# Schedule of the Pool engine's weight-cast DMAs around the first attention layer's row scaling

A Trainium2 kernel in raw Bass, reviewed for correctness before it was run.

## The reference

~~~python
import numpy as np
import jax
import jax.numpy as jnp
def _softmax(x, axis=-1):
    return jax.nn.softmax(x, axis=axis)
def _gelu(x):
    return jax.nn.gelu(x, approximate=True)
def _silu(x):
    return jax.nn.silu(x)
def _sigmoid(x):
    return jax.nn.sigmoid(x)
def _layernorm(x, axis=-1, eps=1e-05):
    m = jnp.mean(x, axis=axis, keepdims=True)
    v = jnp.var(x, axis=axis, keepdims=True)
    return (x - m) / jnp.sqrt(v + eps)
def _scatter_add(tgt, idx, src, axis=0):
    return tgt.at[idx].add(src)
def _segment_sum(src, seg, n):
    return jax.ops.segment_sum(src, seg, n)
kernel_name = 'mk_gnn_resnorm_d4_gnn_r8_18636d'
def setup_inputs(seed: int=0):
    np.random.seed(seed)
    _w = jnp.asarray
    def _rec_inputs():
        import jax
        import jax.numpy as jnp
        _gk = jax.random.key(seed)
        x = -0.0005207 + 1.001 * jax.random.normal(jax.random.fold_in(_gk, 1), (512, 512), jnp.float32)
        _s = jax.random.randint(jax.random.fold_in(_gk, 2), (4096,), 0, 512, jnp.int32)
        _d = jax.random.randint(jax.random.fold_in(_gk, 3), (4096,), 0, 512, jnp.int32)
        _loop = jnp.arange(512, dtype=jnp.int32)
        src = jnp.concatenate([_s, _d, _loop])
        dst = jnp.concatenate([_d, _s, _loop])
        _o = jnp.argsort(dst, stable=True)
        src = src[_o]
        dst = dst[_o]
        edge_type_4 = jax.random.randint(jax.random.fold_in(_gk, 13), (8704,), 0, 4, jnp.int32)
        edge_weight = jax.random.uniform(jax.random.fold_in(_gk, 14), (8704,), jnp.float32, 0.0, 0.999996)
        return (x, src, dst, edge_type_4, edge_weight)
    x, src, dst, edge_type_4, edge_weight = _rec_inputs()
    def _L0_gnn_setup():
        import jax, jax.numpy as jnp
        import numpy as np
        EMBED_DIM = 512
        NUM_HEADS = 8
        HEAD_DIM = EMBED_DIM // NUM_HEADS
        N = 512
        E = 16384
        EPS = 1e-05
        NEG = -1000000000.0
        def layer_norm(x, g, b):
            mu = jnp.mean(x, axis=-1, keepdims=True)
            var = jnp.mean(jnp.square(x - mu), axis=-1, keepdims=True)
            return (x - mu) * jax.lax.rsqrt(var + EPS) * g + b
        key = jax.random.key(seed)
        ks = jax.random.split(key, 12)
        D = EMBED_DIM
        s = 1.0 / np.sqrt(D)
        return {'x': jax.random.normal(ks[0], (N, D), jnp.float32), 'edge_index': jax.random.randint(ks[1], (2, E), 0, N, jnp.int64), 'edge_weight': jax.random.uniform(ks[2], (E,), jnp.float32), 'Wqkv': jax.random.normal(ks[3], (3 * D, D), jnp.float32) * s, 'bqkv': jnp.zeros((3 * D,), jnp.float32), 'Wo': jax.random.normal(ks[4], (D, D), jnp.float32) * s, 'bo': jnp.zeros((D,), jnp.float32), 'W1': jax.random.normal(ks[5], (D, D), jnp.float32) * s, 'b1': jnp.zeros((D,), jnp.float32), 'g1': jnp.ones((D,), jnp.float32), 'beta1': jnp.zeros((D,), jnp.float32), 'g2': jnp.ones((D,), jnp.float32), 'beta2': jnp.zeros((D,), jnp.float32)}
    _L0_gnn_all = _L0_gnn_setup()
    _L0_gnn_in = {k: v for k, v in _L0_gnn_all.items() if k in ('Wqkv', 'bqkv', 'Wo', 'bo', 'W1', 'b1', 'g1', 'beta1', 'g2', 'beta2')}
    del _L0_gnn_all
    def _L1_gnn_setup():
        import jax, jax.numpy as jnp
        import numpy as np
        N_NODES = 1250
        N_EDGES = 20000
        D_IN = 512
        D_OUT = 512
        key = jax.random.key(seed)
        k1, k2, k3 = jax.random.split(key, 3)
        x = jax.random.normal(k1, (N_NODES, D_IN), dtype=jnp.float32)
        W = jax.random.normal(k2, (D_IN, D_OUT), dtype=jnp.float32) * (1.0 / np.sqrt(D_IN))
        b = jnp.zeros((D_OUT,), dtype=jnp.float32)
        edge_index = jax.random.randint(k3, (2, N_EDGES), 0, N_NODES, dtype=jnp.int32)
        return {'x': x, 'W': W, 'b': b, 'edge_index': edge_index}
    _L1_gnn_all = _L1_gnn_setup()
    _L1_gnn_in = {k: v for k, v in _L1_gnn_all.items() if k in ('W', 'b')}
    del _L1_gnn_all
    def _L2_gnn_setup():
        import jax, jax.numpy as jnp
        import numpy as np
        N = 1250
        E = 20000
        DIM = 512
        R = 4
        EPS = 1e-05
        def layer_norm(h, w, b):
            mu = jnp.mean(h, axis=-1, keepdims=True)
            var = jnp.mean((h - mu) ** 2, axis=-1, keepdims=True)
            return (h - mu) * jax.lax.rsqrt(var + EPS) * w + b
        key = jax.random.key(seed)
        ks = jax.random.split(key, 12)
        s = 0.02
        inp = {'x': jax.random.normal(ks[0], (N, DIM), dtype=jnp.float32), 'edge_index': jax.random.randint(ks[1], (2, E), 0, N, dtype=jnp.int64), 'edge_type': jax.random.randint(ks[2], (E,), 0, R, dtype=jnp.int64), 'self_W': jax.random.normal(ks[3], (DIM, DIM), dtype=jnp.float32) * s, 'self_b': jnp.zeros((DIM,), dtype=jnp.float32), 'rel_W': jax.random.normal(ks[4], (R, DIM, DIM), dtype=jnp.float32) * s, 'rel_b': jnp.zeros((R, DIM), dtype=jnp.float32), 'ln1_w': jnp.ones((DIM,), dtype=jnp.float32), 'ln1_b': jnp.zeros((DIM,), dtype=jnp.float32), 'W1': jax.random.normal(ks[5], (DIM, 2 * DIM), dtype=jnp.float32) * s, 'b1': jnp.zeros((2 * DIM,), dtype=jnp.float32), 'W2': jax.random.normal(ks[6], (2 * DIM, DIM), dtype=jnp.float32) * s, 'b2': jnp.zeros((DIM,), dtype=jnp.float32), 'ln2_w': jnp.ones((DIM,), dtype=jnp.float32), 'ln2_b': jnp.zeros((DIM,), dtype=jnp.float32)}
        return inp
    _L2_gnn_all = _L2_gnn_setup()
    _L2_gnn_in = {k: v for k, v in _L2_gnn_all.items() if k in ('self_W', 'self_b', 'rel_W', 'rel_b', 'ln1_w', 'ln1_b', 'W1', 'b1', 'W2', 'b2', 'ln2_w', 'ln2_b')}
    del _L2_gnn_all
    def _L3_gnn_setup():
        import jax, jax.numpy as jnp
        import numpy as np
        N, E, DM, H, DFF = (2500, 80000, 512, 8, 256)
        DK = DM // H
        def _layernorm(x, g, b, eps=1e-05):
            mu = jnp.mean(x, axis=-1, keepdims=True)
            var = jnp.mean(jnp.square(x - mu), axis=-1, keepdims=True)
            return (x - mu) * jax.lax.rsqrt(var + eps) * g + b
        key = jax.random.key(seed)
        ks = jax.random.split(key, 12)
        s = 0.02
        h = jax.random.normal(ks[0], (N, DM), dtype=jnp.float32)
        src = jax.random.randint(ks[1], (E,), 0, N, dtype=jnp.int32)
        dst = jnp.sort(jax.random.randint(ks[2], (E,), 0, N, dtype=jnp.int32))
        return {'h': h, 'src': src, 'dst': dst, 'Wq': jax.random.normal(ks[3], (DM, DM), dtype=jnp.float32) * s, 'Wk': jax.random.normal(ks[4], (DM, DM), dtype=jnp.float32) * s, 'Wv': jax.random.normal(ks[5], (DM, DM), dtype=jnp.float32) * s, 'Wo': jax.random.normal(ks[6], (DM, DM), dtype=jnp.float32) * s, 'ln1_g': jnp.ones((DM,), jnp.float32), 'ln1_b': jnp.zeros((DM,), jnp.float32), 'ln2_g': jnp.ones((DM,), jnp.float32), 'ln2_b': jnp.zeros((DM,), jnp.float32), 'W1': jax.random.normal(ks[7], (DM, DFF), dtype=jnp.float32) * s, 'b1': jnp.zeros((DFF,), jnp.float32), 'W2': jax.random.normal(ks[8], (DFF, DM), dtype=jnp.float32) * s, 'b2': jnp.zeros((DM,), jnp.float32)}
    _L3_gnn_all = _L3_gnn_setup()
    _L3_gnn_in = {k: v for k, v in _L3_gnn_all.items() if k in ('Wq', 'Wk', 'Wv', 'Wo', 'ln1_g', 'ln1_b', 'ln2_g', 'ln2_b', 'W1', 'b1', 'W2', 'b2')}
    del _L3_gnn_all
    return {'x': x, 'src': src, 'dst': dst, 'edge_type_4': edge_type_4, 'edge_weight': edge_weight, 'L0_gnn_Wqkv': _L0_gnn_in['Wqkv'], 'L0_gnn_bqkv': _L0_gnn_in['bqkv'], 'L0_gnn_Wo': _L0_gnn_in['Wo'], 'L0_gnn_bo': _L0_gnn_in['bo'], 'L0_gnn_W1': _L0_gnn_in['W1'], 'L0_gnn_b1': _L0_gnn_in['b1'], 'L0_gnn_g1': _L0_gnn_in['g1'], 'L0_gnn_beta1': _L0_gnn_in['beta1'], 'L0_gnn_g2': _L0_gnn_in['g2'], 'L0_gnn_beta2': _L0_gnn_in['beta2'], 'L1_gnn_W': _L1_gnn_in['W'], 'L1_gnn_b': _L1_gnn_in['b'], 'L2_gnn_self_W': _L2_gnn_in['self_W'], 'L2_gnn_self_b': _L2_gnn_in['self_b'], 'L2_gnn_rel_W': _L2_gnn_in['rel_W'], 'L2_gnn_rel_b': _L2_gnn_in['rel_b'], 'L2_gnn_ln1_w': _L2_gnn_in['ln1_w'], 'L2_gnn_ln1_b': _L2_gnn_in['ln1_b'], 'L2_gnn_W1': _L2_gnn_in['W1'], 'L2_gnn_b1': _L2_gnn_in['b1'], 'L2_gnn_W2': _L2_gnn_in['W2'], 'L2_gnn_b2': _L2_gnn_in['b2'], 'L2_gnn_ln2_w': _L2_gnn_in['ln2_w'], 'L2_gnn_ln2_b': _L2_gnn_in['ln2_b'], 'L3_gnn_Wq': _L3_gnn_in['Wq'], 'L3_gnn_Wk': _L3_gnn_in['Wk'], 'L3_gnn_Wv': _L3_gnn_in['Wv'], 'L3_gnn_Wo': _L3_gnn_in['Wo'], 'L3_gnn_ln1_g': _L3_gnn_in['ln1_g'], 'L3_gnn_ln1_b': _L3_gnn_in['ln1_b'], 'L3_gnn_ln2_g': _L3_gnn_in['ln2_g'], 'L3_gnn_ln2_b': _L3_gnn_in['ln2_b'], 'L3_gnn_W1': _L3_gnn_in['W1'], 'L3_gnn_b1': _L3_gnn_in['b1'], 'L3_gnn_W2': _L3_gnn_in['W2'], 'L3_gnn_b2': _L3_gnn_in['b2']}
def reference(x, src, dst, edge_type_4, edge_weight, L0_gnn_Wqkv, L0_gnn_bqkv, L0_gnn_Wo, L0_gnn_bo, L0_gnn_W1, L0_gnn_b1, L0_gnn_g1, L0_gnn_beta1, L0_gnn_g2, L0_gnn_beta2, L1_gnn_W, L1_gnn_b, L2_gnn_self_W, L2_gnn_self_b, L2_gnn_rel_W, L2_gnn_rel_b, L2_gnn_ln1_w, L2_gnn_ln1_b, L2_gnn_W1, L2_gnn_b1, L2_gnn_W2, L2_gnn_b2, L2_gnn_ln2_w, L2_gnn_ln2_b, L3_gnn_Wq, L3_gnn_Wk, L3_gnn_Wv, L3_gnn_Wo, L3_gnn_ln1_g, L3_gnn_ln1_b, L3_gnn_ln2_g, L3_gnn_ln2_b, L3_gnn_W1, L3_gnn_b1, L3_gnn_W2, L3_gnn_b2):
    import jax
    import jax.numpy as jnp
    def _L0_gnn_ref(x, edge_index, edge_weight, Wqkv, bqkv, Wo, bo, W1, b1, g1, beta1, g2, beta2):
        import jax, jax.numpy as jnp
        import numpy as np
        EMBED_DIM = 512
        NUM_HEADS = 8
        HEAD_DIM = EMBED_DIM // NUM_HEADS
        N = 512
        E = 16384
        EPS = 1e-05
        NEG = -1000000000.0
        def layer_norm(x, g, b):
            mu = jnp.mean(x, axis=-1, keepdims=True)
            var = jnp.mean(jnp.square(x - mu), axis=-1, keepdims=True)
            return (x - mu) * jax.lax.rsqrt(var + EPS) * g + b
        n = x.shape[0]
        src, dst = (edge_index[0], edge_index[1])
        diag = jnp.arange(n)
        bias = jnp.full((n, n), NEG, dtype=x.dtype)
        bias = bias.at[diag, diag].set(0.0)
        bias = bias.at[dst, src].set(edge_weight.astype(x.dtype))
        qkv = x @ Wqkv.T + bqkv
        q, k, v = jnp.split(qkv, 3, axis=-1)
        q = q.reshape(n, NUM_HEADS, HEAD_DIM).transpose(1, 0, 2)
        k = k.reshape(n, NUM_HEADS, HEAD_DIM).transpose(1, 0, 2)
        v = v.reshape(n, NUM_HEADS, HEAD_DIM).transpose(1, 0, 2)
        scores = jnp.einsum('hnd,hmd->hnm', q, k) / np.sqrt(HEAD_DIM)
        scores = scores + bias[None, :, :]
        attn = jax.nn.softmax(scores, axis=-1)
        out = jnp.einsum('hnm,hmd->hnd', attn, v)
        out = out.transpose(1, 0, 2).reshape(n, EMBED_DIM)
        attn_out = out @ Wo.T + bo
        h = layer_norm(x + attn_out, g1, beta1)
        h = layer_norm(h + (h @ W1.T + b1), g2, beta2)
        return h
    def _L1_gnn_ref(x, W, b, edge_index):
        import jax, jax.numpy as jnp
        import numpy as np
        N_NODES = 1250
        N_EDGES = 20000
        D_IN = 512
        D_OUT = 512
        N = x.shape[0]
        self_loops = jnp.arange(N, dtype=edge_index.dtype)
        src = jnp.concatenate([edge_index[0], self_loops])
        dst = jnp.concatenate([edge_index[1], self_loops])
        ones = jnp.ones(src.shape[0], dtype=x.dtype)
        deg = jax.ops.segment_sum(ones, dst, num_segments=N)
        dinv_sqrt = jnp.where(deg > 0, jax.lax.rsqrt(deg), 0.0)
        norm = dinv_sqrt[src] * dinv_sqrt[dst]
        h = x @ W
        msgs = h[src] * norm[:, None]
        agg = jax.ops.segment_sum(msgs, dst, num_segments=N)
        return jax.nn.relu(agg + b)
    def _L2_gnn_ref(x, edge_index, edge_type, self_W, self_b, rel_W, rel_b, ln1_w, ln1_b, W1, b1, W2, b2, ln2_w, ln2_b):
        import jax, jax.numpy as jnp
        import numpy as np
        N = 1250
        E = 20000
        DIM = 512
        R = 4
        EPS = 1e-05
        def layer_norm(h, w, b):
            mu = jnp.mean(h, axis=-1, keepdims=True)
            var = jnp.mean((h - mu) ** 2, axis=-1, keepdims=True)
            return (h - mu) * jax.lax.rsqrt(var + EPS) * w + b
        n = x.shape[0]
        src, dst = (edge_index[0], edge_index[1])
        h_all = jnp.einsum('nd,rdf->nrf', x, rel_W) + rel_b
        msg = h_all[src, edge_type]
        agg = jax.ops.segment_sum(msg, dst, num_segments=n)
        deg = jax.ops.segment_sum(jnp.ones_like(dst, dtype=x.dtype), dst, num_segments=n)
        agg = agg / jnp.maximum(deg, 1.0)[:, None]
        h = x @ self_W + self_b + agg
        x1 = layer_norm(x + h, ln1_w, ln1_b)
        f = jax.nn.gelu(x1 @ W1 + b1, approximate=False) @ W2 + b2
        out = layer_norm(x1 + f, ln2_w, ln2_b)
        return out
    def _L3_gnn_ref(h, src, dst, Wq, Wk, Wv, Wo, ln1_g, ln1_b, ln2_g, ln2_b, W1, b1, W2, b2):
        import jax, jax.numpy as jnp
        import numpy as np
        N, E, DM, H, DFF = (2500, 80000, 512, 8, 256)
        DK = DM // H
        def _layernorm(x, g, b, eps=1e-05):
            mu = jnp.mean(x, axis=-1, keepdims=True)
            var = jnp.mean(jnp.square(x - mu), axis=-1, keepdims=True)
            return (x - mu) * jax.lax.rsqrt(var + eps) * g + b
        n = h.shape[0]
        q = (h @ Wq).reshape(n, H, DK)
        k = (h @ Wk).reshape(n, H, DK)
        v = (h @ Wv).reshape(n, H, DK)
        e = jnp.einsum('ehd,ehd->eh', k[src], q[dst]) / np.sqrt(DK).astype(np.float32)
        m = jax.ops.segment_max(e, dst, num_segments=n)
        ex = jnp.exp(e - m[dst])
        z = jax.ops.segment_sum(ex, dst, num_segments=n)
        attn = ex / z[dst]
        a = jax.ops.segment_sum(attn[:, :, None] * v[src], dst, num_segments=n)
        a = a.reshape(n, DM)
        o = a @ Wo
        x = _layernorm(h + o, ln1_g, ln1_b)
        f = jax.nn.relu(x @ W1 + b1) @ W2 + b2
        return _layernorm(x + f, ln2_g, ln2_b)
    edge_index = jnp.stack([src, dst])
    x = _layernorm(x + _L0_gnn_ref(x, edge_index, edge_weight, L0_gnn_Wqkv, L0_gnn_bqkv, L0_gnn_Wo, L0_gnn_bo, L0_gnn_W1, L0_gnn_b1, L0_gnn_g1, L0_gnn_beta1, L0_gnn_g2, L0_gnn_beta2), axis=-1)
    x = _layernorm(x + _L1_gnn_ref(x, L1_gnn_W, L1_gnn_b, edge_index), axis=-1)
    x = _layernorm(x + _L2_gnn_ref(x, edge_index, edge_type_4, L2_gnn_self_W, L2_gnn_self_b, L2_gnn_rel_W, L2_gnn_rel_b, L2_gnn_ln1_w, L2_gnn_ln1_b, L2_gnn_W1, L2_gnn_b1, L2_gnn_W2, L2_gnn_b2, L2_gnn_ln2_w, L2_gnn_ln2_b), axis=-1)
    x = _layernorm(x + _L3_gnn_ref(x, src, dst, L3_gnn_Wq, L3_gnn_Wk, L3_gnn_Wv, L3_gnn_Wo, L3_gnn_ln1_g, L3_gnn_ln1_b, L3_gnn_ln2_g, L3_gnn_ln2_b, L3_gnn_W1, L3_gnn_b1, L3_gnn_W2, L3_gnn_b2), axis=-1)
    return x
_drawn_inputs = setup_inputs
def setup_inputs(seed=0):
    import zlib
    import numpy as np
    out = dict(_drawn_inputs(seed))
    spreads = {'L0_gnn_bqkv': (0.0, 0.1),
     'L0_gnn_bo': (0.0, 0.1),
     'L0_gnn_b1': (0.0, 0.1),
     'L0_gnn_g1': (1.0, 0.2),
     'L0_gnn_beta1': (0.0, 0.1),
     'L0_gnn_g2': (1.0, 0.2),
     'L0_gnn_beta2': (0.0, 0.1),
     'L1_gnn_b': (0.0, 0.1),
     'L2_gnn_self_b': (0.0, 0.1),
     'L2_gnn_rel_b': (0.0, 0.318),
     'L2_gnn_ln1_w': (1.0, 0.2),
     'L2_gnn_ln1_b': (0.0, 0.1),
     'L2_gnn_b1': (0.0, 0.432),
     'L2_gnn_b2': (0.0, 0.1),
     'L2_gnn_ln2_w': (1.0, 0.2),
     'L2_gnn_ln2_b': (0.0, 0.1),
     'L3_gnn_ln1_g': (1.0, 0.2),
     'L3_gnn_ln1_b': (0.0, 0.1),
     'L3_gnn_ln2_g': (1.0, 0.2),
     'L3_gnn_ln2_b': (0.0, 0.1),
     'L3_gnn_b1': (0.0, 0.739),
     'L3_gnn_b2': (0.0, 0.1)}
    factors = {'L3_gnn_Wq': 8.0, 'L3_gnn_Wk': 8.0}
    for name, (base, spread) in spreads.items():
        noise = np.random.default_rng([zlib.crc32(name.encode()), seed]).standard_normal(out[name].shape)
        drawn = base * np.exp(spread * noise) if base else spread * noise
        out[name] = jnp.asarray(drawn.astype(out[name].dtype))
    for name, factor in factors.items():
        out[name] = (out[name] * factor).astype(out[name].dtype)
    return out
~~~

## The kernel before

This version failed with a semaphore race:

~~~text
SemaphoreRace: Pool (I-635) waits for semaphore $128 cast1 >= 16, which can be met by Pool (I-617) (incremented it to 16) and also by Pool (I-619) (incremented it to 32): on hardware the wait may pass after either.
~~~

Parts that the change does not touch are left out, as marked.

~~~python
from contextlib import ExitStack
import numpy as np
import concourse.bass as bass
from concourse import mybir
F32, F32R = mybir.dt.float32, mybir.dt.float32r
F16, BF16 = mybir.dt.float16, mybir.dt.bfloat16
I32, U32, I16 = mybir.dt.int32, mybir.dt.uint32, mybir.dt.int16
ALU = mybir.AluOpType
ACT = mybir.ActivationFunctionType
AX_X = mybir.AxisListType.X
P = 128
N = 512
D = 512
T = N // P
K = D // P
E = 8704
CHUNKS = E // P
WINDOW = 3
GROUP = 4
CELLS = N * N
HEADS = 8
HD = D // HEADS
ITEMS = HEADS * T
RING = 4
TBLOCKS = CHUNKS // RING
CBLOCKS = (8, 9)
FIRST_PLACED = 2
BASE = 4736.0
MIDDLE = 2304.0
ROUND = 12582912.0
MASK = 1e9
OUT_OF_RANGE = float(2 ** 20)
EPS = 1e-5
WSLOTS = 3
SP = 6
# ... lines 36 to 38 left out
WEIGHTS = ([("w0_q", K, D), ("w0_k", K, D), ("w0_v", K, D), ("w0_o", K, D), ("w0_1", K, D), ("w1", K, D), ("w2_self", K, D)]
# ... lines 40 to 42 left out
W = {name: n for n, (name, _, _) in enumerate(WEIGHTS)}
QUARTERS = [(n, k) for n, (name, ks, _) in enumerate(WEIGHTS) for k in range(ks) if name != "w0_k"]
# ... lines 45 to 92 left out
PLAN = psum_plan()
LOWS_AT = {**{6 + 4 * f: (0, [f]) for f in range(K)}, **{22 + 8 * f: (2, [f]) for f in range(K)}}
PAIR = 2 * T
BATCHES = ITEMS // 4
# ... lines 97 to 99 left out
W_LAST = {"w0_q": ("q0", 3), "w0_k": ("k0", 3), "w0_v": ("v0", 3), "w0_o": ("o0", 3), "w0_1": ("f0", 3), "w1": ("g1", 3),
          "w2_self": ("self2", 3), **{f"w2_rel{r}": ("msg", r, 3) for r in range(4)}, "w2_1a": ("hid2", 3), "w2_1b": ("hid2", 7), "w2_2a": ("f2", 3), "w2_2b": ("f2", 3),
          "w3_q": ("q3", 3), "w3_k": ("k3", 3), "w3_v": ("v3", 3), "w3_o": ("o3", 3), "w3_1": ("hid3", 3), "w3_2": ("f3", 3)}
def build(nc, x0, x0t, edges, edge_rows, edge_w, weights, rows_of, cols_of, rel_b, ident_d, iota_d, later_d, out):
    keys_dram = nc.dram_tensor("edge_keys", (1, E), F32, kind="Internal").ap()
    bias_dram = nc.dram_tensor("edge_bias", (CELLS, 1), F32, kind="Internal").ap()
    by_tile = lambda d: d.rearrange("(i p n) o -> p i (n o)", i=T, p=P)
    with ExitStack() as ctx:
        def sb(name, shape, dt):
            return ctx.enter_context(nc.sbuf_tensor(name, shape, dt))
        def region(*phases):
            made = {}
            for phase in phases[:-1]:
                with ExitStack() as c:
                    for name, shape, dt in phase:
                        made[name] = c.enter_context(nc.sbuf_tensor(name, shape, dt))
# ... lines 116 to 118 left out
        def sem(name):
            return ctx.enter_context(nc.semaphore(name))
        bank = [ctx.enter_context(nc.psum_tensor(f"bank{b}", [P, 512], F32)) for b in range(8)]
        ident = sb("ident", [P, P], F32)
        early = region([("iota", [P, 2 * N], F16)], [("call_b", [P, 2, N], I16)])
        iota = early["iota"]
        ident_r = sb("ident_r", [P, P], F32R)
        const = sb("const", [P, 4], F32)
        ef = sb("ef", [P, 3, CHUNKS], F32)
        ew = sb("ew", [P, CHUNKS], F32)
        ewn = sb("ewn", [P, CHUNKS], F32)
        key = sb("key", [P, CHUNKS], F32)
        dup = sb("dup", [P, CHUNKS], F32)
        digit = sb("digit", [P, CHUNKS], F32)
        pair_dst = sb("pair_dst", [P, CHUNKS], F32)
        cell_at = sb("cell_at", [P, CHUNKS], U32)
        cols = sb("cols", [P, 18], F32)
        total_z = sb("total_z", [P, 40], F32)
        neg = sb("neg", [P, 40], F32)
        square = sb("square", [P, 40], F32)
        shift = sb("shift", [P, 40], F32)
        std = sb("std", [P, 40], F32)
        rstd = sb("rstd", [P, 40], F32)
        peak = sb("peak", [P, 2 * ITEMS], F32)
        total = sb("total", [P, 2 * ITEMS], F32)
        scale = sb("scale", [P, 2 * ITEMS], F32)
        deg = sb("deg", [P, 6, T], F32)
        masks = sb("masks", [P, 4, P], F32R)
        wh = [sb(f"wh{s}", [P, K, D], F32R) for s in range(WSLOTS)]
        wl = [sb(f"wl{s}", [P, K, D], F32R) for s in range(WSLOTS)]
        wraw = sb("wraw", [P, 3, D], F32)
        nbias = sb("nbias", [P, T, N], F32)
        xh = region([("keyb", [P, E + (WINDOW - 1) * P], F32)],
                    [("gap7", [P, 24 * 256], F32), ("ql", [P, K, N], F32R)],
                    [("counts", [P, 2, 2, T, N], I16), ("x", [P, T, D], F32), ("h", [P, T, D], F32),
                     ("rel_rows", [P, D], F32), ("deg_rows", [P, N], F32)])
        keyb, counts, x, h, rel_rows, deg_rows, ql = (xh[k] for k in ("keyb", "counts", "x", "h", "rel_rows", "deg_rows", "ql"))
        yk = region([("kl", [P, K, N], F32R)], [("y", [P, T, D], F32)])
        kl, y = yk["kl"], yk["y"]
        th = sb("th", [P, K, N], F32R)
        tl = sb("tl", [P, K, N], F32R)
        pars = region([("gap9", [P, 4 * D], F32), ("call_a", [P, 2, N], I16)], [("par", [P, 5, D], F32)])
        par, call_of = pars["par"], (pars["call_a"], early["call_b"])
        add2 = sb("add2", [P, D], F32R)
        second = sb("second", [P, 1], F32)
        ab = region([("ei", [P, 3, CHUNKS], I32), ("er", [CHUNKS, 2, P], I32), ("row_key", [CHUNKS, P], F32),
                     ("minus", [P, P], BF16), ("offset", [P, N], BF16)],
                    [("gap4", [P, 8 * 256], F32), ("whole", [P, 2, N], F32), ("rows", [P, D], F32), ("gap5", [P, 2 * 256], F32), ("counts0", [P, 2, 2, T, N], I16)],
                    [("rowh1", [P, T, D], F32R), ("rowl1", [P, T, D], F32R)],
                    [("rel_add", [P, 4, D], F32), ("gap6", [P, 8 * 256], F32), ("counth", [P, T, N], F32R), ("countl", [P, T, N], F32R)],
                    [("gap", [P, 24 * 256], F32), ("hidden", [P, 4, N], F32)],
                    [("qh", [P, K, N], F32R), ("kh", [P, K, N], F32R), ("v", [P, T, D], F32), ("sp", [P, 4, N], F32)])
        cc = region([("hot", [P, RING, 3, N], BF16), ("packed", [P, 8, N], F32), ("later", [P, WINDOW * P], F16), ("eq", [P, GROUP, WINDOW * P], F16)],
                    [("gap10", [P, T, N], F32), ("cph", [P, T, N], F32R), ("cpl", [P, T, N], F32R), ("waste", [P, N], F32)],
                    [("hidh", [P, 8, N], F32R), ("hidl", [P, 8, N], F32R)],
                    [("msgh", [P, 2, T, D], F32R), ("msgl", [P, 2, T, D], F32R)],
                    [("probT", [P, 4, T, N], F32)])
        hidden, rows, whole, counts0, minus, offset = (ab[k] for k in ("hidden", "rows", "whole", "counts0", "minus", "offset"))
        waste = {False: cc["waste"], True: ab["gap"][:, 0:N]}
        qh, kh, v = (ab[k] for k in ("qh", "kh", "v"))
        sp = [ab["sp"][:, n, :] for n in range(4)] + [rel_rows, deg_rows]
        rowh1, rowl1, rel_add, counth, countl = (ab[k] for k in ("rowh1", "rowl1", "rel_add", "counth", "countl"))
        hot, packed, cph, cpl = (cc[k] for k in ("hot", "packed", "cph", "cpl"))
        later, eq = cc["later"], cc["eq"]
        ei, er, row_key = ab["ei"], ab["er"], ab["row_key"]
        msgh, msgl, hidh, hidl, probT = (cc[k] for k in ("msgh", "msgl", "hidh", "hidl", "probT"))
        full = [sem(f"full{b}") for b in range(8)]
        free = [sem(f"free{b}") for b in range(8)]
        s = {n: sem(n) for n in (
            "ld_edge", "ld_rows", "ld_ew", "ld_iota", "ld_later", "ld_ident", "ld_xt", "ld_x", "ld_w0", "ld_w1", "ld_w2", "cast0", "cast1", "w_low", "ld_rel", "ld_cols",
            "dve_chain", "act_chain", "pool_chain", "ld_k", "k_high", "k_low", "row_keys", "keys_stored", "dups", "placed", "dups_done", "w_high",
            "centre_set", "hot_ready", "hot_used1", "hot_used2",
            "x_high", "x_low", "res_ready", "rows_clear", "ld_bias", "add2_ready", "bias_init", "bias_cleared", "bias_loaded",
            "hi_ready", "unpacked", "q_high", "k_high2", "q_ready", "k_ready", "v_ready", "exped", "inverse", "scaled",
            "th_ready", "const_ready", "call_summed", "counts_back", "log_in", "log_ready", "root", "dinv",
            "bias3_ready", "masks_ready", "cph_ready", "cpl_ready", "rowh_ready", "rowl_ready", "counth_ready", "countl_ready",
            "msg_added", "msgh_ready", "msgl_ready", "msg_used", "hidh_ready", "hidl_ready", "end_normed", "stored")}
        summed = [sem(f"summed{L}") for L in range(10)]
        dev = [sem(f"dev{L}") for L in range(10)]
        shifted = [sem(f"shifted{L}") for L in range(10)]
        normed = [sem(f"normed{L}") for L in range(10)]
        ld_keys = [sem(f"ld_keys{k}") for k in range(4)]
        scattered = [sem(f"scattered{k}") for k in range(WINDOW)]
        ld_par = [sem(f"ld_par{k}") for k in range(5)]
        def wait_full(eng, name):
            b, n = PLAN[name]
            eng.wait_ge(full[b], n + 1)
        def wait_freed(eng, name):
            b, n = PLAN[name]
            eng.wait_ge(free[b], n + 1)
        def frees(ins, name):
            ins.then_inc(free[PLAN[name][0]], 1)
            return ins
        def ps(name):
            return bank[PLAN[name][0]]
        def chainer(eng, semaphore):
            count = [0]
            def link(ins):
                count[0] += 1
                ins.then_inc(semaphore, 1)
                eng.wait_ge(semaphore, count[0])
            return link
        block = ctx.enter_context(nc.Block())
        def piece(n, k):
            name, _, width = WEIGHTS[n]
            return weights[name][k * P:(k + 1) * P, :]
        @block.sync
        def _(sp_):
            eng = sp_
            eng.dma_start(iota[:], iota_d.to_broadcast([P, 2 * N])).then_inc(s["ld_iota"], 16)
            eng.dma_start(ei[:], edges.rearrange("a p c -> p a c")).then_inc(s["ld_edge"], 16)
            eng.dma_start(er[:], edge_rows.rearrange("a c p -> c a p")).then_inc(s["ld_rows"], 16)
            eng.dma_start(later[:], later_d).then_inc(s["ld_later"], 16)
            eng.dma_start(ew[:], edge_w).then_inc(s["ld_ew"], 16)
            eng.dma_start(ident[:], ident_d).then_inc(s["ld_ident"], 16)
            eng.wait_ge(s["rows_clear"], 1)
            for n, name in enumerate(("b0_o", "b0_1", "b2_self", "b2_2")):
                eng.dma_start(rows[32 * n:32 * n + 2, :], rows_of[name].to_broadcast([2, D])).then_inc(s["ld_bias"], 16)
            eng.dma_start(y[:], x0t.rearrange("(k p) n -> p k n", p=P)).then_inc(s["ld_xt"], 16)
            def load_par(slot, name):
                eng.dma_start(par[:, slot, :], rows_of[name].to_broadcast([P, D])).then_inc(ld_par[slot], 16)
            def raw(q):
                n, k = QUARTERS[q]
                if q >= 3:
                    eng.wait_ge(s["w_low"], q - 2)
                width = WEIGHTS[n][2]
                eng.dma_start(wraw[:, q % 3, 0:width], piece(n, k)).then_inc(s[f"ld_w{q % 3}"], 16)
            for q in range(3):
                raw(q)
            eng.dma_start(cols[:], cols_of).then_inc(s["ld_cols"], 16)
            raw(3)
            eng.wait_ge(s["x_low"], K)
            eng.dma_start(y[:], weights["w0_k"].rearrange("(k p) n -> p k n", p=P)).then_inc(s["ld_k"], 16)
            for q in range(4, 7):
                raw(q)
            for slot, name in ((0, "b0_v"), (1, "c0_2"), (2, "g0_1"), (3, "c0_1")):
                eng.dma_start(par[:, slot, :], rows_of[name].to_broadcast([P, D])).then_inc(ld_par[slot], 16)
            raw(7)
            eng.wait_ge(s["dups_done"], 1)
            for k in range(WINDOW):
                eng.wait_ge(scattered[k], 16 * len(range(k, CHUNKS, WINDOW)))
            eng.dma_start(nbias[:], by_tile(bias_dram)).then_inc(s["bias_loaded"], 16)
            eng.wait_ge(s["bias_loaded"], 16)
            eng.dma_start(x[:], x0.rearrange("(i p) d -> p i d", p=P)).then_inc(s["ld_x"], 16)
            for q in range(8, len(QUARTERS)):
                if q == QUARTERS.index((6, 3)):
                    eng.wait_ge(s["cph_ready"], T)
                    eng.wait_ge(s["cpl_ready"], T)
                    load_par(4, "g0_2")
                    eng.wait_ge(s["res_ready"], T)
                    load_par(1, "b1")
                    eng.wait_ge(normed[0], T)
                    load_par(2, "g2_1")
                    load_par(3, "c2_1")
                    wait_freed(eng, ("v0", 3))
                    load_par(0, "g2_2")
                    eng.wait_ge(summed[2], T)
                    load_par(4, "c2_2")
                raw(q)
                if q == QUARTERS.index((7, 0)):
                    wait_full(eng, ("z1", K - 1))
                    for r in range(4):
                        eng.dma_start(rel_add[:, r, :], rel_b[r:r + 1, :].to_broadcast([P, D])).then_inc(s["ld_rel"], 16)
            for i in range(T):
                if i < T - 2:
                    eng.wait_ge(normed[9], i + 1)
                else:
                    eng.wait_ge(s["end_normed"], i - 1)
                eng.dma_start(out.rearrange("(i p) d -> p i d", p=P)[:, i, :], x[:, i, :]).then_inc(s["stored"], 16)
            eng.wait_ge(s["stored"], 16 * T)
        @block.gpsimd
        def _(pool):
            link = chainer(pool, s["pool_chain"])
            def cast(n):
                name, ks, width = WEIGHTS[n]
                if n >= WSLOTS:
                    before = WEIGHTS[n - WSLOTS][0]
                    wait_full(pool, W_LAST[before])
                pool.dma_start(wh[n % WSLOTS][:, 0:ks, 0:width], weights[name].rearrange("(k p) d -> p k d", p=P)).then_inc(s[f"cast{n % 2}"], 16)
            def low(n, parts=None):
                _, ks, width = WEIGHTS[n]
                if n >= 3:
                    pool.wait_ge(s[f"cast{n % 2}"], 16 * (n // 2 - (0 if n % 2 else 1)))
                for k in range(ks) if parts is None else parts:
                    q = QUARTERS.index((n, k))
                    pool.wait_ge(s[f"ld_w{q % 3}"], 16 * (q // 3 + 1))
                    if n < 3:
                        pool.wait_ge(s["w_high"], q + 1)
                    pool.tensor_tensor(wl[n % WSLOTS][:, k, 0:width], wraw[:, q % 3, 0:width], wh[n % WSLOTS][:, k, 0:width],
                                       ALU.subtract).then_inc(s["w_low"], 1)
            pool.memset(minus[:], -18.0).then_inc(s["centre_set"], 1)
            pool.memset(offset[:], 4736.0).then_inc(s["centre_set"], 1)
            pool.wait_ge(s["centre_set"], 2)
            pool.memset(offset[0:4, :], 4768.0).then_inc(s["centre_set"], 1)
            pool.memset(rows[:], 0.0).then_inc(s["rows_clear"], 1)
            def scale_rows(a, base, mask, work, asked):
                for m in range(ITEMS):
                    p, i, e, hd = item(m)
                    c = base + m
                    pool.wait_ge(s["inverse"], c + 1)
                    pool.tensor_scalar(sp[m % SP][:], sp[m % SP][:], scale[:, c:c + 1], 1.0 if mask is None else mask(i), ALU.mult, ALU.mult)\
                        .then_inc(s["scaled"], 1)
                    if m in work:
                        low(*work[m])
                    if m == 11:
                        cast(asked)
            def next_residual(a, slot):
                wait_full(pool, ("score", a, ITEMS - 1))
                for i in range(T):
                    pool.tensor_tensor(y[:, i, :], x[:, i, :], par[:, slot, :], ALU.add).then_inc(s["res_ready"], 1)
            pool.wait_ge(s["hot_ready"], 2)
            pool.memset(nbias[:], -8.0 * MASK).then_inc(s["bias_init"], 1)
            pool.wait_ge(s["bias_init"], 1)
            for i in range(T):
                link(pool.affine_select(out=nbias[:, i, :], in_=nbias[:, i, :], pattern=[[-1, N]], compare_op=ALU.not_equal,
                                        fill=0.0, base=P * i, channel_multiplier=1))
            pool.dma_start(by_tile(bias_dram), nbias[:]).then_inc(s["bias_cleared"], 16)
            for f in range(K):
                pool.wait_ge(s["x_high"], f + 1)
                pool.wait_ge(s["hot_ready"], RING + 1 + f)
                pool.tensor_tensor(tl[:, f, :], y[:, f, :], th[:, f, :], ALU.subtract).then_inc(s["x_low"], 1)
            pool.wait_ge(s["bias_cleared"], 16)
            for c in range(CHUNKS):
                if c in LOWS_AT:
                    low(*LOWS_AT[c])
                if c % 2 == 0:
                    pool.wait_ge(s["placed"], c // 2 + 1)
                if c >= WINDOW:
                    pool.wait_ge(scattered[c % WINDOW], 16 * (c // WINDOW))
                pool.indirect_dma_start(out=bias_dram, out_offset=bass.IndirectOffsetOnAxis(ap=cell_at[:, c:c + 1], axis=0),
                                        in_=ewn[:, c:c + 1], in_offset=None,
                                        bounds_check=CELLS - 1, oob_is_err=False).then_inc(scattered[c % WINDOW], 16)
            cast(3)
            cast(5)
            scale_rows(0, 0, None, {6 + 3 * j: (n, [f]) for j, (n, f) in enumerate((n, f) for n in (3, 4) for f in range(K))}, 4)
            pool.wait_ge(s["ld_x"], 16)
            pool.wait_ge(ld_par[1], 16)
            next_residual(0, 1)
            cast(6)
            cast(7)
            pool.wait_ge(normed[2], T)
            low(5)
            low(6)
            low(7)
            cast(8)
            pool.wait_ge(normed[3], T)
            low(8)
            cast(9)
            low(9)
            cast(10)
            low(10)
            cast(11)
            low(11)
            cast(12)
            low(12)
            pool.wait_ge(s["bias3_ready"], T)
            pool.wait_ge(ld_par[4], 32)
            for i in range(T):
                pool.tensor_tensor(y[:, i, :], x[:, i, :], par[:, 4, :], ALU.add).then_inc(s["res_ready"], 1)
            cast(13)
            pool.wait_ge(normed[4], T)
            low(13)
            cast(14)
            low(14)
            cast(15)
            low(15)
            cast(16)
            cast(17)
            pool.wait_ge(normed[6], T)
            low(16)
            low(17)
            cast(18)
            low(18)
            cast(19)
            scale_rows(3, ITEMS, lambda i: deg[:, 4, i:i + 1],
                       {4 + 3 * j: (n, [f]) for j, (n, f) in enumerate([(19, 0), (19, 1), (19, 2), (19, 3), (20, 0), (20, 1)])}, 20)
            pool.wait_ge(ld_par[1], 48)
            next_residual(3, 1)
        @block.tensor
        def _(pe):
            def begin(name):
                b, n = PLAN[name]
                if n:
                    pe.wait_ge(free[b], n)
            def finish(mm, name):
                mm.then_inc(full[PLAN[name][0]], 1)
            def bias(name, n):
                begin(name)
                pe.matmul(ps(name)[:], masks[:, n, :], add2[:], start=True, stop=False)
            def half_columns(name, w, count, t, src, ln, late):
                w_ready(w)
                for part in range(2):
                    cut = slice(2 * P * part, 2 * P * (part + 1))
                    turned(t, 2 * part)(0)
                    turned(t, 2 * part + 1)(0)
                    for f in range(count):
                        if part == 0:
                            begin((name, f))
                        for k in range(K):
                            weight_h, weight_l = w_tile(w, f)(k)
                            target = ps((name, f))[:, cut]
                            pe.matmul(target, weight_l, th[:, k, cut], start=k == 0, stop=False)
                            pe.matmul(target, weight_h, tl[:, k, cut], start=False, stop=False)
                            mm = pe.matmul(target, weight_h, th[:, k, cut], start=False, stop=k == K - 1)
                        if part == 1:
                            finish(mm, (name, f))
                        elif f in late:
                            turn(t, src, ln, late[f])
            def product(name, left, right, ks=K, start=True, stop=True, ready=None):
                for k in range(ks):
                    if ready is not None:
                        ready(k)
                    (ah, al), (bh, bl) = left(k), right(k)
                    pe.matmul(ps(name)[:], al, bh, start=start and k == 0, stop=False)
                    pe.matmul(ps(name)[:], ah, bl, start=False, stop=False)
                    mm = pe.matmul(ps(name)[:], ah, bh, start=False, stop=stop and k == ks - 1)
                return mm
            def w_ready(n):
                pe.wait_ge(s["w_low"], QUARTERS.index((n, WEIGHTS[n][1] - 1)) + 1)
            def w_tile(n, c=None):
                def get(k):
                    cut = slice(0, WEIGHTS[n][2]) if c is None else slice(c * P, (c + 1) * P)
                    return wh[n % WSLOTS][:, k, cut], wl[n % WSLOTS][:, k, cut]
                return get
            def t_tile(i=None):
                cut = slice(0, N) if i is None else slice(i * P, (i + 1) * P)
                return lambda k: (th[:, k, cut], tl[:, k, cut])
            def chunk(c, total_c, sweep, slot, names, last):
                pe.wait_ge(s["hot_ready"], total_c)
                for n, name in enumerate(names):
                    i, kind = n % T, n // T
                    mm = pe.matmul(ps(name)[:], hot[:, slot, 0, i * P:(i + 1) * P], hot[:, slot, 1 + kind, :],
                                   start=False, stop=last, skip_group_check=True)
                    if last:
                        finish(mm, name)
                if not last:
                    mm.then_inc(s[f"hot_used{sweep}"], 1)
            def sweep(w, blocks, before, names):
                for name in names:
                    begin(name)
                    pe.matmul(ps(name)[:], minus[:], offset[:], start=True, stop=False, skip_group_check=True)
                for slot in range(RING):
                    chunk(slot, before + slot + 1, w, slot, names, False)
                with pe.Fori(1, blocks - 1) as b:
                    for slot in range(RING):
                        chunk(None, b * RING + (before + slot + 1), w, slot, names, False)
                c = (blocks - 1) * RING
                if w == 1:
                    for slot in range(RING):
                        chunk(c + slot, before + c + slot + 1, w, slot, names, slot == RING - 1)
                else:
                    for slot in range(RING - 2):
                        chunk(c + slot, before + c + slot + 1, w, slot, names, False)
                    pe.wait_ge(s["hot_ready"], before + c + RING)
                    for n, name in enumerate(names):
                        i, kind = n % T, n // T
                        for slot in range(RING - 2, RING):
                            mm = pe.matmul(ps(name)[:], hot[:, slot, 0, i * P:(i + 1) * P], hot[:, slot, 1 + kind, :],
                                           start=False, stop=slot == RING - 1, skip_group_check=True)
                        finish(mm, name)
            def columns(name, w, ready, ks=K, n=K):
                w_ready(w)
                ready(0)
                for f in range(n):
                    begin((name, f))
                    finish(product((name, f), w_tile(w, f), t_tile(), ks), (name, f))
            def key_column(name, w, f):
                begin((name, f))
                finish(product((name, f), w_tile(w, f), t_tile()), (name, f))
            def rows(name, w, ready, ks=K):
                w_ready(w)
                for i in range(T):
                    ready(i)
                    begin((name, i))
                    finish(product((name, i), t_tile(i), w_tile(w), ks), (name, i))
            def row_tile(name, i, w, add, ready):
                bias((name, i), add)
                finish(product((name, i), t_tile(i), w_tile(w), K, start=False, ready=ready), (name, i))
            def turn(t, src, ln, i):
                pe.wait_ge(normed[ln], i + 1)
                begin((f"turn{t}", i))
                for f in range(K):
                    mm = pe.transpose(ps((f"turn{t}", i))[:, f * P:(f + 1) * P], src[:, i, f * P:(f + 1) * P], ident[:])
                finish(mm, (f"turn{t}", i))
            def turned(t, i):
                return lambda k: wait_freed(pe, (f"turn{t}", i)) if k == 0 else None
            def mixed(a, i):
                return lambda k: wait_freed(pe, ("mix", a, k)) if i == 0 else None
            def attention(a, base, keys, w):
                first, v_done = 4 * (a // 3), 4 * (a // 3 + 1)
                for b in range(BATCHES + 2):
                    for q in (2 * b, 2 * b + 1):
                        if q >= ITEMS // 2:
                            break
                        if q % T == 0:
                            pe.wait_ge(s["q_ready"], first + q // T + 1)
                            pe.wait_ge(s["k_ready"], first + q // T + 1)
                        for part, (left, right) in enumerate(((ql, kh), (qh, kl), (qh, kh))):
                            for m in (2 * q, 2 * q + 1):
                                p, i, e, hd = item(m)
                                rows_ = slice(HD * e, HD * e + HD)
                                if part == 0:
                                    begin(("score", a, m))
                                mm = pe.matmul(ps(("score", a, m))[:], left[rows_, p, i * P:(i + 1) * P], right[rows_, p, :],
                                               start=part == 0, stop=part == 2)
                                if part == 2:
                                    finish(mm, ("score", a, m))
                    for t in range(4 * b - 4, 4 * b):
                        if 0 <= t < ITEMS:
                            pe.wait_ge(s["scaled"], base + t + 1)
                            begin(("probT", a, t))
                            for j in range(T):
                                mm = pe.transpose(ps(("probT", a, t))[:, j * P:(j + 1) * P], sp[t % SP][:, j * P:(j + 1) * P], ident[:])
                            finish(mm, ("probT", a, t))
                    if b < K - 1:
                        key_column(keys, w, b + 1)
                    quarters = [(p, j) for p in range(HEADS // 2) for j in range(T) if min(2 * p + 3 + j // 2, BATCHES + 1) == b]
                    for p, j in quarters:
                        name = ("mix", a, p)
                        if j == 0:
                            for t in range(PAIR * p + PAIR - 3, PAIR * p + PAIR):
                                wait_freed(pe, ("probT", a, t))
                            if p == 0:
                                pe.wait_ge(s["v_ready"], v_done)
                            begin(name)
                        for e in range(2):
                            hd = 2 * p + e
                            mm = pe.matmul(ps(name)[HD * e:HD * e + HD, :], v[:, j, hd * HD:(hd + 1) * HD],
                                           probT[:, hd % 4, j, :], start=j == 0, stop=j == T - 1, skip_group_check=True)
                        if j == T - 1:
                            finish(mm, name)
            pe.wait_ge(s["centre_set"], 3)
            before = 0
            for c in range(2):
                sweep(1 + c, CBLOCKS[c], before, [("counts", c, b) for b in range(8)])
                before += CBLOCKS[c] * RING
            columns("q0", 0, lambda i: pe.wait_ge(s["x_low"], K))
            pe.wait_ge(s["k_low"], K)
            key_column("k0", 1, 0)
            rows("v0", 2, lambda i: None)
            pe.wait_ge(s["ld_ident"], 16)
            attention(0, 0, "k0", 1)
            pe.wait_ge(s["add2_ready"], 2)
            pe.wait_ge(s["masks_ready"], 4)
            w_ready(3)
            for i in range(T):
                row_tile("o0", i, 3, 0, mixed(0, i))
                if i >= 2:
                    turn(0, h, 0, i - 2)
            for i in range(T):
                begin(("countsT", i))
                pe.wait_ge(s["cpl_ready"], T)
                for j in range(T):
                    target, cut = ps(("countsT", i))[:, j * P:(j + 1) * P], slice(i * P, (i + 1) * P)
                    pe.matmul(target, cpl[:, j, cut], ident_r[:], start=True, stop=False)
                    mm = pe.matmul(target, cph[:, j, cut], ident_r[:], start=False, stop=True)
                finish(mm, ("countsT", i))
            w_ready(4)
            row_tile("f0", 0, 4, 1, turned(0, 0))
            turn(0, h, 0, 2)
            row_tile("f0", 1, 4, 1, turned(0, 1))
            turn(0, h, 0, 3)
            row_tile("f0", 2, 4, 1, turned(0, 2))
            row_tile("f0", 3, 4, 1, turned(0, 3))
            def by_source(names, rowh, rowl, high, low, count, ready):
                for k in range(T):
                    ready(k)
                    for f in range(K):
                        if k == 0:
                            begin(names[f])
                        cut = slice(f * P, (f + 1) * P)
                        pe.matmul(ps(names[f])[:], rowl[:, k, cut], high[:, k, :], start=k == 0, stop=False)
                        pe.matmul(ps(names[f])[:], rowh[:, k, cut], low[:, k, :], start=False, stop=False)
                        mm = pe.matmul(ps(names[f])[:], rowh[:, k, cut], high[:, k, :], start=False, stop=k == T - 1)
                        if k == T - 1:
                            finish(mm, names[f])
# ... lines 595 to 953 left out
        def _(dve):
# ... lines 955 to 1034 left out
            for slot in range(RING):
                build_chunk(slot, slot)
            for n, value in enumerate((EPS, ROUND, -ROUND)):
                link(dve.memset(const[:, n:n + 1], value))
            link(dve.scalar_tensor_tensor(out=key[:], in0=dst, scalar=float(N), in1=src, op0=ALU.mult, op1=ALU.add))
# ... lines 1040 to 1426 left out
def kernel(**inputs):
# ... lines 1428 to 1431 left out
    def give(name, a):
        a = np.ascontiguousarray(a)
        arrays[name] = a
        return nc.dram_tensor(name, a.shape, mybir.dt.from_np(a.dtype), kind="ExternalInput").ap()
# ... lines 1436 to 1440 left out
    qkv = give("w0_qkv", get["L0_gnn_Wqkv"].T)
    for n, part in enumerate("qkv"):
        weights[f"w0_{part}"] = qkv[:, n * D:(n + 1) * D]
    weights["w0_o"] = give("w0_o", get["L0_gnn_Wo"].T)
# ... lines 1445 to 1450 left out
    up, down = give("w2_1", get["L2_gnn_W1"]), give("w2_2", get["L2_gnn_W2"])
    for n, half in enumerate("ab"):
        weights[f"w2_1{half}"] = up[:, n * D:(n + 1) * D]
        weights[f"w2_2{half}"] = down[n * D:(n + 1) * D, :]
# ... lines 1455 to 1469 left out
    out = nc.dram_tensor("result", (N, D), F32, kind="ExternalOutput").ap()
# ... lines 1471 to 1476 left out
~~~

## The change

The Pool engine loads each weight from weight 3 on with a casting DMA into one of three `wh` slots, signals on `cast0` or `cast1` by the weight's parity, and later subtracts to form the low part in `wl`. The change stops casts 3 and 5 from being issued back to back on `cast1`. `scale_rows` now takes a map from item number to weight, so cast 4 is issued after item 11 and cast 5 after item 14, once the low parts of weight 3 are under way. The last attention layer keeps its single cast through the same map, `{11: 20}`.

~~~diff
--- before.py
+++ after.py
@@ -319,10 +319,10 @@
                     pool.tensor_scalar(sp[m % SP][:], sp[m % SP][:], scale[:, c:c + 1], 1.0 if mask is None else mask(i), ALU.mult, ALU.mult)\
                         .then_inc(s["scaled"], 1)
                     if m in work:
                         low(*work[m])
-                    if m == 11:
-                        cast(asked)
+                    if m in asked:
+                        cast(asked[m])
             def next_residual(a, slot):
                 wait_full(pool, ("score", a, ITEMS - 1))
                 for i in range(T):
                     pool.tensor_tensor(y[:, i, :], x[:, i, :], par[:, slot, :], ALU.add).then_inc(s["res_ready"], 1)
@@ -348,10 +348,9 @@
                 pool.indirect_dma_start(out=bias_dram, out_offset=bass.IndirectOffsetOnAxis(ap=cell_at[:, c:c + 1], axis=0),
                                         in_=ewn[:, c:c + 1], in_offset=None,
                                         bounds_check=CELLS - 1, oob_is_err=False).then_inc(scattered[c % WINDOW], 16)
             cast(3)
-            cast(5)
-            scale_rows(0, 0, None, {6 + 3 * j: (n, [f]) for j, (n, f) in enumerate((n, f) for n in (3, 4) for f in range(K))}, 4)
+            scale_rows(0, 0, None, {6 + 3 * j: (n, [f]) for j, (n, f) in enumerate((n, f) for n in (3, 4) for f in range(K))}, {11: 4, 14: 5})
             pool.wait_ge(s["ld_x"], 16)
             pool.wait_ge(ld_par[1], 16)
             next_residual(0, 1)
             cast(6)
@@ -390,9 +389,9 @@
             cast(18)
             low(18)
             cast(19)
             scale_rows(3, ITEMS, lambda i: deg[:, 4, i:i + 1],
-                       {4 + 3 * j: (n, [f]) for j, (n, f) in enumerate([(19, 0), (19, 1), (19, 2), (19, 3), (20, 0), (20, 1)])}, 20)
+                       {4 + 3 * j: (n, [f]) for j, (n, f) in enumerate([(19, 0), (19, 1), (19, 2), (19, 3), (20, 0), (20, 1)])}, {11: 20})
             pool.wait_ge(ld_par[1], 48)
             next_residual(3, 1)
         @block.tensor
         def _(pe):
~~~

## The check

The check is the build for the chip, then a run in the instruction-level simulator with its race detector on. The run must end, and the outputs must be finite and agree with the reference within bounds. The ways it can end:

A. it passes
B. a data race: two accesses to the same memory (SBUF, PSUM or DRAM) that nothing orders, a PSUM bank conflict among them
C. a semaphore race: a wait that different increments can meet, or an increment or clear that is not ordered with a wait and can change what the wait sees
D. deadlock or hang: instructions wait on each other for ever, whether the build finds the cycle, the simulator stops, or the run times out
E. NaN or inf turns up in an output or on the way
F. wrong values: finite, but they differ from the reference by more than the check allows
G. a read of memory that was never written or still holds another tile's data, or an access out of bounds
H. the build refuses the kernel: no space, an operand or instruction that the hardware rules do not allow, or a check of the builder such as low-precision accumulation
I. the chip stops the program with an error

## The review, before the run

**Semaphore `cast1`, odd weights (highest risk).** Casts 3, 5, 7 and so on each add 16. `low(n)` waits for `16 * (n // 2 - (0 if n % 2 else 1))`, which is 16 for n=3, 32 for n=5 and 48 for n=7. The count identifies one DMA if every earlier cast of that parity has been waited for before the next is issued. The Trainium skill's page on DMA bandwidth and descriptors says that two DMAs in flight on one semaphore can satisfy a wait early. It also says that sharing a queue does not order their completion. The earlier report agrees: I-617 and I-619 are both Pool DMAs and were still called ambiguous.

Pool program order after the change:
- `cast(3)` is issued, heading for 16.
- Items 6, 9 and 12 run `low(3,[0..2])` and wait for 16 with only cast 3 outstanding. The reported ambiguity at the first of these is gone.
- Item 14 runs `cast(5)`, heading for 32.
- Item 15 runs `low(3,[3])` and waits for 16 again with cast 5 in flight. Pool has already observed 16 at item 6, so a detector that follows happens-before should accept this. A stricter one would report it.
- Items 18 to 27 run `low(4,…)`, which of the two cast semaphores waits on `cast0` only.
- After `next_residual(0, 1)` come `cast(6)` and `cast(7)`. Cast 7 is also on `cast1`, heading for 48.
- After `pool.wait_ge(normed[2], T)`, `low(5)` waits for `cast1 >= 32`.

No wait for `cast1 >= 32` stands between `cast(5)` and `cast(7)`. Cast 7 first waits for `W_LAST["w0_1"] = ("f0", 3)`. That matmul depends on weight 4 through `w_ready(4)` and not on the landing of weight 5. The consumer of weight 5 is `g1`, which waits on `w_low`, and `low(5)` produces that later.

Casts 5 and 7 are therefore unordered. With 16 known from cast 3, either one brings the count to 32. The wait in `low(5)` can be met by cast 5 or by cast 7, which is the same pattern as the reported error one pair later. If cast 7 lands first, Pool subtracts a `wh[2]` that is not fully loaded. This wait deserves the least trust.

**Semaphore `cast0`, even weights.** Cast 4 at item 11 is waited for from item 18, before `cast(6)`. `low(6)` precedes `cast(8)`, and later even casts alternate the same way. Safe.

**Later odd casts.** `low(7)` precedes `cast(9)`, and casts 11, 13, 15, 17 and 19 each follow the preceding odd `low`. Safe.

**Last attention layer.** `{11: 20}` reproduces the old behaviour. `low(20,…)` starts at item 16. Safe.

**Weight slots.** Cast 5 overwrites `wh[2]`, guarded by `wait_full` on `("v0", 3)`. Cast 4 waits for `("k0", 3)` and cast 3 for `("q0", 3)`. `wl` is written only after those waits. Safe.

**Progress.** `v0` is complete before attention starts, so `cast(5)` at item 14 does not block. `k0,3` is computed in batch 2. By then PE needs only items up to 7 scaled, and Pool has finished item 11 before it waits. No cycle.

**Staging ring.** `wraw` has three slots with one semaphore each. `raw(q)` waits for `w_low >= q - 2`, so each slot's previous load was consumed. The order of the `low` calls is unchanged. Safe.

**Numerics, shapes, memory.** No operand, dtype, tile or address changes. The values in simulated order are as before.

Chances: A 5%, B 3%, C 88%, D 1%, E 0.5%, F 1%, G 0.5%, H 0.5%, I 0.5%.

Forecast: C

## The result

The version deadlocked.

~~~text
DeadlockException: Deadlock detected!
simulate(): machine quiescent with 50 timeline(s) still parked — deadlock:
  core 0 I-114: parked on SemWait { wait: SyncWait { sync_type: semaphore, id: 129, ant_name: Some("w_low"), wait_mode: sem_ge_imm, wait_value: Some(17), wait_reg: None }, receive_overhead_ns: 0 }
  core 0 I-1944: parked on DeviceAcquire { device: Engine { engine: PE, component: WAIT_STAGE }, role: OTHER, parts: DeviceParts { mask: 65535, mode: 0 } }
  core 0 I-1944: parked on SemWait { wait: SyncWait { sync_type: semaphore, id: 114, ant_name: Some("free6"), wait_mode: sem_ge_imm, wait_value: Some(13), wait_reg: None }, receive_overhead_ns: 29 }
  core 0 I-1946: parked on DeviceAcquire { device: Engine { engine: PE, component: WAIT_STAGE }, role: OTHER, parts: DeviceParts { mask: 65535, mode: 0 } }
  core 0 I-1947: parked on DeviceAcquire { device: Engine { engine: PE, component: WAIT_STAGE }, role: OTHER, parts: DeviceParts { mask: 65535, mode: 0 } }
  core 0 I-1948: parked on DeviceAcquire { device: Engine { engine: PE, component: WAIT_STAGE }, role: OTHER, parts: DeviceParts { mask: 65535, mode: 0 } }
  core 0 I-1949: parked on DeviceAcquire { device: Engine { engine: PE, component: WAIT_STAGE }, role: OTHER, parts: DeviceParts { mask: 65535, mode: 0 } }
  core 0 I-1950: parked on DeviceAcquire { device: Engine { engine: PE, component: WAIT_STAGE }, role: OTHER, parts: DeviceParts { mask: 65535, mode: 0 } }
  core 0 I-1951: parked on DeviceAcquire { device: Engine { engine: PE, component: WAIT_STAGE }, role: OTHER, parts: DeviceParts { mask: 65535, mode: 0 } }
  core 0 I-1952: parked on DeviceAcquire { device: Engine { engine: PE, component: WAIT_STAGE }, role: OTHER, parts: DeviceParts { mask: 65535, mode: 0 } }
  core 0 I-1962: parked on DeviceAcquire { device: Engine { engine: PE, component: WAIT_STAGE }, role: OTHER, parts: DeviceParts { mask: 65535, mode: 0
~~~

## The repair

A later version passed the same check. Against the failing version:

~~~diff
--- before.py
+++ after.py
@@ -255,19 +255,19 @@
                 eng.dma_start(par[:, slot, :], rows_of[name].to_broadcast([P, D])).then_inc(ld_par[slot], 16)
             raw(7)
             eng.wait_ge(s["dups_done"], 1)
             for k in range(WINDOW):
                 eng.wait_ge(scattered[k], 16 * len(range(k, CHUNKS, WINDOW)))
             eng.dma_start(nbias[:], by_tile(bias_dram)).then_inc(s["bias_loaded"], 16)
             eng.wait_ge(s["bias_loaded"], 16)
             eng.dma_start(x[:], x0.rearrange("(i p) d -> p i d", p=P)).then_inc(s["ld_x"], 16)
             for q in range(8, len(QUARTERS)):
-                if q == QUARTERS.index((6, 3)):
+                if q == QUARTERS.index((5, 2)):
                     eng.wait_ge(s["cph_ready"], T)
                     eng.wait_ge(s["cpl_ready"], T)
                     load_par(4, "g0_2")
                     eng.wait_ge(s["res_ready"], T)
                     load_par(1, "b1")
                     eng.wait_ge(normed[0], T)
                     load_par(2, "g2_1")
                     load_par(3, "c2_1")
                     wait_freed(eng, ("v0", 3))
@@ -348,21 +348,21 @@
                 pool.indirect_dma_start(out=bias_dram, out_offset=bass.IndirectOffsetOnAxis(ap=cell_at[:, c:c + 1], axis=0),
                                         in_=ewn[:, c:c + 1], in_offset=None,
                                         bounds_check=CELLS - 1, oob_is_err=False).then_inc(scattered[c % WINDOW], 16)
             cast(3)
             scale_rows(0, 0, None, {6 + 3 * j: (n, [f]) for j, (n, f) in enumerate((n, f) for n in (3, 4) for f in range(K))}, {11: 4, 14: 5})
             pool.wait_ge(s["ld_x"], 16)
             pool.wait_ge(ld_par[1], 16)
             next_residual(0, 1)
             cast(6)
-            cast(7)
             pool.wait_ge(normed[2], T)
             low(5)
+            cast(7)
             low(6)
             low(7)
             cast(8)
             pool.wait_ge(normed[3], T)
             low(8)
             cast(9)
             low(9)
             cast(10)
             low(10)
~~~

## Which parts matter

Each of these was run through the same check:

- only the part of the repair at lines 264 to 264 (from `if q == QUARTERS.index((6, 3)):`) of the failing version: failed with a semaphore race ("SemaphoreRace: Pool (I-723) waits for semaphore $128 cast1 >= 32, which can be met by Pool (I-660) (incremented it to 32) and also by Pool (I-720) (incremented it to 48): on hardware the wait may pass after either.")
- only the part of the repair at lines 357 to 360 (from `cast(7)`) of the failing version: deadlocked, as before

## Why

The fault is a cycle between the sync engine and Pool, closed through the first block's last layer norm. Every line counted here was already in the version that failed with the race.

**What the message says.** I-114 is parked on `w_low` >= 17. `raw(q)` waits for `w_low` >= `q - 2`, so q = 19. No `w_ready` wait asks for 17, because those ask for a weight's last quarter plus one: 4, 8, 12, 16, 20.

`QUARTERS` skips `w0_k` and K is 4. Weight 0 takes 0 to 3, weight 2 takes 4 to 7, weight 3 takes 8 to 11, weight 4 takes 12 to 15, weight 5 takes 16 to 19 and weight 6 takes 20 to 23. So q = 19 is quarter (5, 3), and the 17th increment is the first subtraction of `low(5)`.

**Code order.**
- Sync: `raw(19)` stands in the loop before the block guarded by `if q == QUARTERS.index((6, 3)):`, which is q = 23. That block holds the only printed load of the second gain, `load_par(4, "g0_2")`.
- Pool: `pool.wait_ge(normed[2], T)` stands before `low(5)`. All earlier low parts, for weights 0, 2, 3 and 4, give only 16 increments.

**The cycle.** Sync waits at `raw(19)` for `low(5)`. `low(5)` stands behind the wait on `normed[2]`. `normed[2]` closes the first block, whose output needs the gain `g0_2`. That load stands behind `raw(19)`. The code that consumes the gain and signals `normed[2]` is left out, so this link is inferred from the reference and the load's position.

**Why it appears only now.** The earlier version stopped at a `cast1 >= 16` wait. On Pool, only `low(3)` asks for that value, and it runs inside `scale_rows`, before `low(5)`. Removing that race let the run go on to the cycle.

**The repair.** Moving the guard to `QUARTERS.index((5, 2))`, q = 18, puts the parameter loads before `raw(18)`. The raws before it, up to q = 17, need at most 15 increments, and weights 0 to 4 supply 16. Nothing ahead of the loads then needs `low(5)`. This is a cure. With that line alone the deadlock was gone and the run stopped on `cast1 >= 32`, met by 32 and by 48.

Moving `cast(7)` below `low(5)` has nothing to do with the deadlock: alone, it deadlocked as before. It cures the second fault, because the wait for 32 is then passed before cast 7 can add to `cast1`. Both parts are needed to pass.

By the count, a guard at q = 19 would also come ahead of the blocked raw; not run.

**Not settled.** The printed list is cut off and does not identify Pool's parked instruction. Pool may stand at `normed[2]` or at the `("f0", 3)` wait of `cast(7)`; the second part-run shows that moving `cast(7)` does not help either way. PE's wait on `free6` >= 13 fits a stall downstream, but the bank plan is left out.

## On a chip

Yes, it should hang on the chip too: the code's waits form a cycle that no timing opens, given the inferred link from the gain to `normed[2]`. The Trainium skill's page on debugging hangs lists an unsatisfiable set of semaphore waits among the causes of a kernel-level hang. No run on a chip is shown.

## The review in hindsight

The race that the review forecast is real. With only the sync line repaired, the tool reported `cast1 >= 32` met by 32 and by 48, as the review had worked out for casts 5 and 7. It was not the first failure, because Pool never got that far.

The line "After `pool.wait_ge(normed[2], T)`, `low(5)` waits for `cast1 >= 32`." is right as program order. What went wrong is that the review took the wait on `normed[2]` as passed. The "Progress" paragraph followed only PE and the casts around items 11 and 14. The "Staging ring" line used `w_low >= q - 2` to show that slots are not overwritten, and never asked who must supply the count.

Counting would have shown the trouble. Before `low(5)`, `w_low` stops at 16, so `raw(19)` blocks. The block at `QUARTERS.index((6, 3))`, q = 23, is behind it and contains the only printed load of `g0_2`, a gain that the first block's output needs. Those sync and Pool lines were all printed; the consumer of the gain was left out.

## What to carry to other kernels

When a race report is removed, trace the whole program for progress from that point on: the earlier stop can hide a deadlock in lines the change does not touch. For an in-order queue that mixes throttled prefetches with one-off loads, count how far the throttle lets it run before each outside wait, and check that every load needed to satisfy that wait is already ahead of that point. A race found further along is the first failure only if every earlier wait on that engine can be met.
